# A change to a kernel

A Trainium2 kernel in raw Bass. Each change is traced through the code before it is run; then its result is given, and at the end why.

## The inputs

From the reference program:

~~~python
kernel_name = 'mk_early_fusion_d2_tok_img768_r4_1d703c'
~~~

The reference program's inputs, by name, type and shape:

~~~text
x: float32 [32, 3, 128, 128]
txt: float32 [32, 32, 192]
L0_tok_weight: float32 [192, 3, 16, 16]
L0_tok_move_bias: float32 [3]
L0_attn_Wq: float32 [192, 192]
L0_attn_bq: float32 [192]
L0_attn_Wk: float32 [192, 192]
L0_attn_bk: float32 [192]
L0_attn_Wv: float32 [192, 192]
L0_attn_bv: float32 [192]
L0_attn_Wo: float32 [192, 192]
L0_attn_bo: float32 [192]
L0_ffn_slots: float32 [64, 192]
L0_ffn_scale: float32 [64]
L0_ffn_fc1_weight: float32 [64, 192, 768]
L0_ffn_fc1_bias: float32 [64, 768]
L0_ffn_fc2_weight: float32 [64, 768, 192]
L0_ffn_fc2_bias: float32 [64, 192]
L0_ffn_norm_weight: float32 [192]
L1_attn_Wq: float32 [192, 192]
L1_attn_Wk: float32 [192, 192]
L1_attn_Wv: float32 [192, 192]
L1_ffn_Wr: float32 [192, 8]
L1_ffn_W1: float32 [8, 192, 768]
L1_ffn_b1: float32 [8, 768]
L1_ffn_W2: float32 [8, 768, 192]
L1_ffn_b2: float32 [8, 192]
~~~

## The kernel

This version passes the check below. Parts that the changes do not touch are left out, as marked.

~~~python
from contextlib import ExitStack
import itertools
import numpy as np
import concourse.bass as bass
from concourse import mybir
F32 = mybir.dt.float32
BF16 = mybir.dt.bfloat16
F32R = mybir.dt.float32r
ALU = mybir.AluOpType
ACT = mybir.ActivationFunctionType
AX = mybir.AxisListType
B = 32
T_IMG, T_TXT = 64, 32
T = T_IMG + T_TXT
D = 192
HALF = D // 2
PATCH, CIN = 16, 3
KP = CIN * PATCH * PATCH
KC = KP // 128
NH, DH = 12, 16
HH = NH // 2
# ... lines 22 to 27 stand in the diff
GS = 8
NGR = NS // GS
SC = 4
SH = NS // 2
KQ = D // 64
UNIT = 2 * KQ * F
NU = 6
PER = 4
NE = 8
NW1, NW2K = NE * F, NE * D
NW2 = FC * NW2K
# ... lines 39 to 42 left out
NTOK = B * T
# ... lines 44 to 47 left out
UNROLL = 4
def item(eng, sem, b, per=1):
    eng.wait_ge(sem, b * per + per)
def reused(eng, sem, b, depth, per=1):
    if not isinstance(b, int) or b >= depth:
        eng.wait_ge(sem, b * per - (depth - 1) * per)
def steps(eng, n, stages, unroll=UNROLL, depth=UNROLL):
    last = max(lag for _, lag in stages)
    first = -(-(last + depth) // unroll) * unroll
    for t in range(first):
        for stage, lag in stages:
            if t >= lag:
                stage(t - lag, (t - lag) % unroll)
    end = n // unroll
    with eng.Fori(first // unroll, end) as j:
        for u in range(unroll):
            for stage, lag in stages:
                stage(j * unroll + (u - lag), (u - lag) % unroll)
    for t in range(end * unroll, n + last):
        for stage, lag in stages:
            if t - lag < n:
                stage(t - lag, (t - lag) % unroll)
def few_steps(n, stages, unroll=2):
    for t in range(n + max(lag for _, lag in stages)):
        for stage, lag in stages:
            if 0 <= t - lag < n:
                stage(t - lag, (t - lag) % unroll)
# ... lines 75 to 86 left out
def build(nc, A):
    with ExitStack() as ctx:
        g = Prog(nc)
        def sem(name):
            return ctx.enter_context(nc.semaphore(name))
        def sb(name, shape, dt=F32):
            return ctx.enter_context(nc.sbuf_tensor(name, shape, dt))
        g.ident = sb("ident", [128, 128])
# ... lines 95 to 97 left out
        g.s_const = sem("s_const")
# ... lines 99 to 109 left out
        g.s_e, g.s_hi, g.s_lo, g.s_top, g.s_b1r = (sem(n) for n in ("s_e", "s_hi", "s_lo", "s_top", "s_b1r"))
        g.s_x = [sem(f"s_x{i}") for i in range(NX)]
        g.s_add = sem("s_add")
        g.s_ring = [sem(f"s_ring{i}") for i in range(NU)]
        psum = ctx.enter_context(nc.psum_tensor("psum", [128, 8, 512], F32))
        g.ps = psum
        with ExitStack() as lists:
            def small(name, shape):
                return lists.enter_context(nc.sbuf_tensor(name, shape, F32))
            with ExitStack() as layer0:
                def small0(name, shape):
                    return layer0.enter_context(nc.sbuf_tensor(name, shape, F32))
                g.ring.append(small0("ring_last", [128, UNIT])[:, :])
                g.nw = small0("nw", [T, D])
                g.slT = small0("slT", [HALF, 2, NS])
                with ExitStack() as weights:
# ... lines 126 to 132 stand in the diff
                    attention0(nc, A, g)
                soft_moe(nc, A, g)
            g.clear_sems()
            held.close()
            expert_weights(nc, g, held)
            g.lg = small("t_lg", [T, B, NE])
            g.colsum = small("t_colsum", [T, NE])
            g.iota, g.padrow = small("iota", [128, 128]), small("padrow", [128, 2])
            g.before, g.tokid = small("before", [T, T]), small("tokid", [T, B])
            g.s_rw = g.phase_sem("s_rw")
            attention1(nc, A, g)
# ... lines 144 to 146 left out
def layernorm_scale(eng_v, eng_s, g, s):
    st = g.stats
    mean, half_diff, var, sq = (g.lnt[:, i, :] for i in range(4))
    if eng_v is not None:
        v = eng_v
        v.tensor_tensor(mean, st[:, :, 1], st[:, :, 4], ALU.add).then_inc(s, 1)
        v.tensor_tensor(half_diff, st[:, :, 1], st[:, :, 4], ALU.subtract).then_inc(s, 1)
        v.tensor_tensor(var, st[:, :, 2], st[:, :, 5], ALU.add).then_inc(s, 1)
# ... lines 155 to 160 left out
        v.reciprocal(g.rstd[:, :], sq).then_inc(s, 1)
# ... lines 162 to 186 left out
def load_attention0(sp, A, g):
    w = g.a0
    sp.dma_start(w["sl"][:, :], A["slots"]).then_inc(g.s_slw, 16)
    sp.dma_start(w["sl_scale"][:, :], A["slot_scale"].unsqueeze(1)).then_inc(g.s_slw, 16)
    sp.dma_start(g.nw[:, :], A["norm_w"].unsqueeze(0).broadcast_to([T, D])).then_inc(g.s_slw, 16)
    sp.dma_start(w["wqk"][0:HALF, :, :], A["a0_wqk"][0:D, :].rearrange("(k p) n -> p k n", k=2)).then_inc(g.s_w0, 16)
    sp.dma_start(w["wqk"][HALF:HALF + 1, 1, :], A["a0_wqk"][D:D + 1, :]).then_inc(g.s_w0, 16)
    sp.dma_start(w["wv"][0:HALF, :, :], A["a0_wv"][0:D, :].rearrange("(k p) n -> p k n", k=2)).then_inc(g.s_w0, 16)
    sp.dma_start(w["wv"][HALF:HALF + 1, 1, :], A["a0_wv"][D:D + 1, :]).then_inc(g.s_w0, 16)
    sp.dma_start(w["wo"][:, :, :], A["a0_wo"].rearrange("(r p) n -> p r n", r=NG)).then_inc(g.s_w0, 16)
    sp.dma_start(w["bo"][:, :], A["a0_bo"].unsqueeze(0).broadcast_to([T, D])).then_inc(g.s_w0, 16)
    sp.dma_start(w["hmask"][:, :], A["head_mask"]).then_inc(g.s_w0, 16)
def embed(nc, A, g):
# ... lines 200 to 205 left out
    with ExitStack() as ctx:
        def sem(name):
            return g.phase_sem(name)
        def sb(name, shape, dt=F32):
            return ctx.enter_context(nc.sbuf_tensor(name, shape, dt))
# ... lines 211 to 216 left out
        ones = sb("ones_e", [128, 128])
        sf = sb("sf", [128, D])
        s_w, s_txt = sem("e_w"), sem("e_txt")
        s_x = [sem(f"e_x{c}") for c in range(NCH)]
        s_ones, s_wsign, s_wabs, s_sfps, s_sf = (sem(n) for n in ("e_ones", "e_wsign", "e_wabs", "e_sfps", "e_sf"))
        s_sign, s_row, s_edge, s_tile, s_out, s_stats, s_ln = (
            sem(n) for n in ("e_sign", "e_row", "e_edge", "e_tile", "e_out", "e_stats", "e_ln"))
        block = ctx.enter_context(nc.Block())
        @block.sync
        def _(sp):
            sp.dma_start(w_raw[:, :, :], A["tok_w"].rearrange("(k p) e -> p k e", p=128)).then_inc(s_w, 16)
            sp.dma_start(move[:, :], A["tok_move"]).then_inc(s_w, 16)
            sp.dma_start(keep[:, :], A["tok_keep"]).then_inc(s_w, 16)
# ... lines 230 to 236 left out
            sp.dma_start(g.ident[:, :], A["ident"]).then_inc(g.s_const, 16)
            load_attention0(sp, A, g)
        @block.gpsimd
        def _(pool):
            pool.memset(ones[:, :], 1.0 / KP).then_inc(s_ones, 1)
            pool.wait_ge(s_w, 48)
# ... lines 243 to 251 left out
        def _(act):
            act.wait_ge(s_w, 48)
# ... lines 254 to 261 left out
            layernorm_scale(None, act, g, s_ln)
        @block.tensor
        def _(pe):
            pe.wait_ge(s_ones, 1)
            pe.wait_ge(s_wabs, 1)
            for k in range(KC):
                mm = pe.matmul(g.ps[:, 7, 0:D], ones[:, :], w_raw[:, k, :], start=(k == 0), stop=(k == KC - 1))
# ... lines 269 to 279 left out
        def _(v):
# ... lines 281 to 284 left out
            def scale_tiles(c):
                for u in range(TPC):
                    v.wait_ge(s_tile, c * TPC + u + 1)
                    for i in range(2):
                        b = c * (2 * TPC) + 2 * u + i
                        v.tensor_tensor(g.h[0:T_IMG, bass.ds(b, 1), :],
                                        g.ps[64 * i:64 * i + 64, u, 0:D].unsqueeze(1),
                                        sf[64 * i:64 * i + 64, :].unsqueeze(1), ALU.mult).then_inc(s_out, 1)
# ... lines 293 to 297 left out
                    v.bn_stats(g.stats[:, bass.ds(c * SPC + i, 1), :].rearrange("p a s -> p (a s)"),
                               g.h[:, bass.ds(c * SPC + i, 1), :].rearrange("p a d -> p (a d)")).then_inc(s_stats, 1)
            v.wait_ge(s_stats, B)
            layernorm_scale(v, None, g, s_ln)
def attention0(nc, A, g):
    with ExitStack() as ctx:
        def sem(name):
            return g.phase_sem("a_" + name)
        def sb(name, shape, dt=F32):
            return ctx.enter_context(nc.sbuf_tensor("a_" + name, shape, dt))
        wqk, wv, wo, bo, hmask, sl, sl_scale = (
# ... lines 309 to 335 stand in the diff
        bank_qk = g.ps[0:HALF, 1, 0:4 * T].rearrange("p (m t) -> p m t", t=T)
        bank_oT = g.ps[:, 2, 0:NG * T].rearrange("p (r t) -> p r t", t=T)
# ... lines 338 to 344 stand in the diff
            for u in range(NU):
# ... lines 346 to 376 stand in the diff
            act.activation(sl_junk[:, :], sl[:, :], ACT.Square, accum_out=sl_n[:, 0:1]).then_inc(s_sl, 1)
# ... lines 378 to 383 stand in the diff
                act.activation(xT[0:HALF, i % 2, :, :],
                               bank_x[0:HALF, 0:2 * T].rearrange("p (k t) -> p k t", k=2), ACT.Copy).then_inc(s_xTs, 1)
# ... lines 386 to 393 stand in the diff
                act.activation(vv[:, i, :, 0:DH],
                               bank_x[0:T, 2 * T:2 * T + D].rearrange("p (h d) -> p h d", d=DH), ACT.Copy).then_inc(s_vs, 1)
            def exponent(b, i):
                item(act, s_sub, b)
                act.activation(p[:, i % 2, :, :], p[:, i % 2, :, :], ACT.Exp, scale=DH ** -0.5).then_inc(s_exp, 1)
            def p_copy(b, rounds):
                for r in rounds:
                    act.wait_ge(s_pTp, b * NG + r + 1)
                    reused(act, s_oTp, b, 1)
                    act.activation(pT[:, r, :, :], bank_pT[r].rearrange("p (h t) -> p h t", t=T),
                                   ACT.Copy).then_inc(s_pTs, 1)
            def p_copy_first(b, i):
# ... lines 406 to 417 stand in the diff
            def norm_input(b, i):
                reused(v, s_xTp, b, 2)
                v.tensor_scalar(xn[:, i % 2, :].unsqueeze(1), g.h[:, bass.ds(b, 1), :], g.rstd[:, bass.ds(b, 1)],
                                g.nmr[:, bass.ds(b, 1)], ALU.mult, ALU.add).then_inc(s_xn, 1)
            def residual(b, i):
                item(v, s_op, b)
                item(v, s_bo, b)
                hb = g.h[:, bass.ds(b, 1), :]
                v.tensor_tensor(hb, bank_out.unsqueeze(1), hb, ALU.add).then_inc(s_res, 1)
                v.wait_ge(s_res, b + 1)
                v.bn_stats(g.stats[:, bass.ds(b, 1), :].rearrange("p a s -> p (a s)"),
                           hb.rearrange("p a d -> p (a d)")).then_inc(s_st, 1)
            def maximum(b, i):
                item(v, s_sc, b)
                v.tensor_reduce(mx[:, i % 2, :].rearrange("p (r h) -> p r h", r=NG), scores, AX.X, ALU.max).then_inc(s_mx, 1)
            def subtract(b, i):
                item(v, s_mx, b)
                reused(v, s_pTp, b, 2, NG)
# ... lines 436 to 451 stand in the diff
            v.reciprocal(sl_n[:, 3:4], sl_n[:, 2:3]).then_inc(s_sl, 1)
            v.wait_ge(s_sl, 3)
# ... lines 454 to 460 stand in the diff
        def _(pe):
            pe.wait_ge(g.s_const, 16)
            pe.wait_ge(s_sl, 4)
            for k in range(2):
                mm = pe.transpose(slT_ps[:, k, :], sl[:, k * HALF:(k + 1) * HALF], g.ident[0:NS, 0:NS])
            mm.then_inc(s_slT, 1)
            pe.wait_ge(s_w, 7 * 16)
            pe.wait_ge(s_set, 1)
            pe.wait_ge(s_sl, 5)
            def transpose_x(b, i):
                item(pe, s_xn, b)
                reused(pe, s_vs, b, 1)
                for hf in range(2):
                    mm = pe.transpose(bank_x[0:HALF, hf * T:(hf + 1) * T], xn[:, i % 2, hf * HALF:(hf + 1) * HALF],
                                      g.ident[0:T, 0:T])
                mm.then_inc(s_xTp, 1)
            def project(b, i):
                item(pe, s_xTs, b)
                reused(pe, s_qks, b, 1)
                k = i % 2
                for m in range(4):
                    pe.matmul(bank_qk[:, m, :], wqk[0:HALF, 0, m * HALF:(m + 1) * HALF], xT[0:HALF, k, 0, :],
                              start=True, stop=False)
                    mm = pe.matmul(bank_qk[:, m, :], wqk[:, 1, m * HALF:(m + 1) * HALF], xT[:, k, 1, :],
                                   start=False, stop=True)
                mm.then_inc(s_qkp, 1)
# ... lines 487 to 499 stand in the diff
                    mm = pe.transpose(bank_pT[r][:, j * T:(j + 1) * T], p[:, i % 2, r * HG + j, :], g.ident[0:T, 0:T])
                mm.then_inc(s_pTp, 1)
# ... lines 502 to 515 stand in the diff
                reused(pe, s_res, b, 2)
                reused(pe, s_oTs, b, 1)
# ... lines 518 to 528 stand in the diff
                reused(pe, s_res, b, 1)
                for r in range(NG):
                    mm = pe.matmul(bank_out, oT[:, r, :], wo[:, r, :], start=(r == 0), stop=(r == NG - 1))
                mm.then_inc(s_op, 1)
            steps(pe, B, [(project, 1), (turn_first, 3), (score, 2), (transpose_x, 0), (attend, 3), (output, 4)])
def soft_moe(nc, A, g):
    with ExitStack() as ctx:
        def sb(name, shape, dt=F32):
            return ctx.enter_context(nc.sbuf_tensor("m_" + name, shape, dt))
        g.yT = sb("yT", [128, KQ, SH, B])
        g.combT = sb("combT", [128, B, T])
        dispatch(nc, A, g)
# ... lines 541 to 543 left out
def dispatch(nc, A, g):
# ... lines 545 to 547 left out
    with ExitStack() as ctx:
        def sem(name):
            return g.phase_sem("d_" + name)
        def sb(name, shape, dt=F32):
            return ctx.enter_context(nc.sbuf_tensor("d_" + name, shape, dt))
        u = sb("u", [T, B, D])
        junk = sb("junk", [T, D])
        xT = sb("xT", [HALF, 2, 2, 2, T])
# ... lines 556 to 566 left out
        (s_neg, s_u, s_sq, s_xTp, s_xTs, s_raw, s_ms, s_root, s_chain, s_scales, s_lg, s_lgT, s_cmx, s_csub, s_cexp,
         s_csum, s_crs, s_c, s_dmx, s_dsub, s_dexp, s_dsum, s_drs, s_d, s_dTp, s_cTp, s_dTs, s_cTs, s_yp, s_ys) = (
             sem(n) for n in ("neg", "u", "sq", "xTp", "xTs", "raw", "ms", "root", "chain", "scales", "lg", "lgT",
                              "cmx", "csub", "cexp", "csum", "crs", "c", "dmx", "dsub", "dexp", "dsum", "drs", "d",
                              "dTp", "cTp", "dTs", "cTs", "yp", "ys"))
        b_x = [g.ps[0:HALF, i, 0:4 * T].rearrange("p (b k t) -> p b k t", b=2, k=2) for i in range(2)]
# ... lines 573 to 583 left out
        def _(v):
# ... lines 585 to 589 left out
            with v.Fori(0, B // UNROLL) as j:
                for i in range(UNROLL):
                    b = j * UNROLL + i
                    v.scalar_tensor_tensor(u[:, bass.ds(b, 1), :], g.h[:, bass.ds(b, 1), :], neg_mean[:, bass.ds(b, 1)],
                                           g.nw[:, :].unsqueeze(1), ALU.add, ALU.mult).then_inc(s_u, 1)
            v.wait_ge(s_root, 1)
            v.reciprocal(in_scale[:, :], root[:, 0, :]).then_inc(s_chain, 1)
# ... lines 597 to 604 left out
            v.reciprocal(lg_scale[:, :], ss[:, :]).then_inc(s_chain, 1)
# ... lines 606 to 609 left out
            def logits(q, i):
# ... lines 611 to 614 left out
                v.tensor_reduce(cs[:, i, 0, :], lg[:, chunk(q), :], AX.X, ALU.max).then_inc(s_cmx, 1)
            def dispatch_max(q, i):
                item(v, s_lgT, q)
                v.tensor_reduce(dsm[:, i, 0, :], b_lgT, AX.X, ALU.max).then_inc(s_dmx, 1)
                item(v, s_dmx, q)
                reused(v, s_dTp, q, 2)
                v.tensor_tensor(dm[:, i, :, :], b_lgT, wide(dsm[:, i, 0, :], T), ALU.subtract).then_inc(s_dsub, 1)
            def combine_sum(q, i):
                item(v, s_cexp, q)
                v.tensor_reduce(cs[:, i, 1, :], lg[:, chunk(q), :], AX.X, ALU.add).then_inc(s_csum, 1)
                item(v, s_csum, q)
                reused(v, s_c, q, 2)
                v.reciprocal(cs[:, i, 2, :], cs[:, i, 1, :]).then_inc(s_crs, 1)
            def dispatch_sum(q, i):
                item(v, s_dexp, q)
                v.tensor_reduce(dsm[:, i, 1, :], dm[:, i, :, :], AX.X, ALU.add).then_inc(s_dsum, 1)
                item(v, s_dsum, q)
                reused(v, s_d, q, 2)
                v.reciprocal(dsm[:, i, 2, :], dsm[:, i, 1, :]).then_inc(s_drs, 1)
# ... lines 634 to 639 left out
        def _(pool):
            def combine_sub(q, i):
                item(pool, s_cmx, q)
                item(pool, s_lgT, q)
                pool.tensor_tensor(lg[:, chunk(q), :], lg[:, chunk(q), :], wide(cs[:, i, 0, :], NS),
                                   ALU.subtract).then_inc(s_csub, 1)
# ... lines 646 to 654 left out
        def _(act):
            act.wait_ge(s_ms, 1)
            act.activation(root[:, 0, :], t_ms[:, :], ACT.Sqrt).then_inc(s_root, 1)
            def x_copy(q, i):
                item(act, s_xTp, q)
                reused(act, s_raw, q, 2)
                act.activation(xT[:, i % 2, :, :, :], b_x[i % 2], ACT.Copy).then_inc(s_xTs, 1)
# ... lines 662 to 676 left out
            def turned_copy(q, i):
                item(act, s_cTp, q)
                act.activation(g.combT[:, chunk(q), :], b_cT, ACT.Copy).then_inc(s_cTs, 1)
            def y_copy(q, i):
                item(act, s_yp, q)
                act.activation(g.yT[:, :, :, chunk(q)].rearrange("p k s b -> p b k s"), b_y,
                               ACT.Copy).then_inc(s_ys, 1)
            few_steps(NQ, [(dispatch_exp, 1), (combine_exp, 1), (turned_copy, 2), (y_copy, 3)])
        @block.tensor
        def _(pe):
            def transpose_x(q, i):
# ... lines 688 to 693 left out
                mm.then_inc(s_xTp, 1)
# ... lines 695 to 720 left out
            def gather(q, i):
                item(pe, s_dTs, q)
                reused(pe, s_ys, q, 1)
                for b in range(CH):
                    for k in range(KQ):
                        for r in range(2):
                            mm = pe.matmul(b_y[64 * r:64 * r + 64, b, k, :], u[:, q * CH + b, 64 * k:64 * k + 64],
                                           dT[:, i, b, SH * r:SH * (r + 1)], start=True, stop=True,
                                           tile_position=(0, 64 * r))
# ... lines 730 to 732 left out
def slot_ffn(nc, A, g):
    with ExitStack() as ctx:
        def sem(name):
            return g.phase_sem("f_" + name)
        def sb(name, shape, dt=F32):
            return ctx.enter_context(nc.sbuf_tensor("f_" + name, shape, dt))
# ... lines 739 to 744 left out
        s_b1, s_b2, s_h1, s_hid_a, s_hid_v, s_hTp, s_hb, s_gelu, s_y2p, s_y2s = (
            sem(n) for n in ("b1", "b2", "h1", "hid_a", "hid_v", "hTp", "hb", "gelu", "y2p", "y2s"))
        s_y2 = [sem(f"y2_{i}") for i in range(2)]
# ... lines 748 to 752 left out
        def _(sp):
            sp.dma_start(b1[:, :, :, :], A["slot_b1"].rearrange("p (g k c) -> p g k c", g=NGR, k=NCK)).then_inc(s_b1, 16)
            for u in range(NU, NGR * PER):
# ... lines 756 to 761 left out
                if u == NU:
                    sp.dma_start(g.y2[NS:2 * NS, :, :], A["fc2_b"].unsqueeze(1).broadcast_to([NS, B, D])).then_inc(s_b2, 16)
            sp.wait_ge(s_b2, 16)
        @block.scalar
        def _(act):
            def evacuate(gr):
                for n in range(2):
# ... lines 769 to 771 left out
                    act.activation(hid[:, 0, n * N2:(n + 1) * N2], b_h[n][0], ACT.Copy).then_inc(s_hid_a, 1)
# ... lines 773 to 791 left out
        def _(v):
# ... lines 793 to 798 left out
            def add_bias(gr):
# ... lines 800 to 820 left out
        def _(pe):
            def landed(u):
                pe.wait_ge(g.s_ring[u % NU], 16 * (u // NU + 1))
            def first(gr):
# ... lines 825 to 830 left out
                for n in range(2):
                    for k in range(KQ):
                        for c in range(SC):
                            for r in range(2):
                                rows = slice(64 * r, 64 * r + 64)
# ... lines 836 to 867 left out
def combine(nc, A, g):
    NB = 8
    with ExitStack() as ctx:
        def sem(name):
            return g.phase_sem("c_" + name)
        s_mm, s_res, s_st, s_ln = (sem(n) for n in ("mm", "res", "st", "ln"))
        block = ctx.enter_context(nc.Block())
        @block.tensor
        def _(pe):
            for b in range(B):
                if b >= NB:
                    pe.wait_ge(s_res, b - NB + 1)
                pe.matmul(g.ps[0:T, b % NB, 0:D], g.combT[:, b, :], g.y2[:, b, :], start=True, stop=True).then_inc(s_mm, 1)
        @block.vector
        def _(v):
            for b in range(B + 1):
                if b < B:
                    v.wait_ge(s_mm, b + 1)
                    v.tensor_tensor(g.h[:, b, :], g.ps[0:T, b % NB, 0:D], g.h[:, b, :], ALU.add).then_inc(s_res, 1)
                if b >= 1:
                    v.wait_ge(s_res, b)
                    v.bn_stats(g.stats[:, b - 1, :], g.h[:, b - 1, :]).then_inc(s_st, 1)
            v.wait_ge(s_st, B)
# ... lines 891 to 894 left out
def attention1(nc, A, g):
    with ExitStack() as ctx:
        def sem(name):
            return g.phase_sem("b_" + name)
        def sb(name, shape, dt=F32):
            return ctx.enter_context(nc.sbuf_tensor("b_" + name, shape, dt))
# ... lines 901 to 904 left out
        mask = sb("mask", [T, T])
        xn = sb("xn", [T, 2, D])
        xT = sb("xT", [HALF, 2, 2, T])
        vv = sb("vv", [T, 4, D])
# ... lines 909 to 912 left out
        pT = sb("pT", [T, 2, T])
        sc = sb("sc", [T, 4, 4])
# ... lines 915 to 917 left out
        ones = sb("ones", [HALF, T])
        s_keep, s_hTp, s_hTs, s_gp, s_gs, s_ones, s_cs = (
            sem(n) for n in ("keep", "hTp", "hTs", "gp", "gs", "ones", "cs"))
        (s_w, s_xn, s_xTp, s_xTs, s_qk, s_v, s_vs, s_ra, s_rot, s_rTp, s_rTs, s_sc, s_msk, s_mx, s_nm, s_exp, s_rs,
         s_pTp, s_pTs, s_o, s_res, s_st, s_ln) = (sem(n) for n in (
# ... lines 923 to 938 left out
        def _(sp):
            sp.dma_start(wqkv[:, :, :], A["a1_wqkv"].rearrange("(k p) n -> p k n", k=2)).then_inc(s_w, 16)
            sp.dma_start(cos[:, :], A["rope_cos"]).then_inc(s_w, 16)
            sp.dma_start(sin[:, :], A["rope_sin"]).then_inc(s_w, 16)
            sp.dma_start(nsin[:, :], A["rope_nsin"]).then_inc(s_w, 16)
            sp.dma_start(mask[:, :], A["causal"]).then_inc(s_w, 16)
            sp.dma_start(wr[:, :, :], A["moe_wr"].rearrange("(k p) e -> p k e", k=2)).then_inc(s_w, 16)
            sp.dma_start(g.iota[:, :], A["iota"]).then_inc(g.s_rw, 16)
            sp.dma_start(g.padrow[:, :], A["padrow"]).then_inc(g.s_rw, 16)
            sp.dma_start(g.before[:, :], A["before"]).then_inc(g.s_rw, 16)
            sp.dma_start(g.tokid[:, :], A["tokid"]).then_inc(g.s_rw, 16)
            sp.dma_start(g.flat[:, 0:NW], A["moe_w"]).then_inc(g.s_e, 16)
        @block.vector
        def _(v):
            v.wait_ge(s_w, 6 * 16)
            def norm_input(b, i):
                reused(v, s_xTp, b, 2)
                v.tensor_scalar(xn[:, i % 2, :].unsqueeze(1), g.h[:, bass.ds(b, 1), :], g.rstd[:, bass.ds(b, 1)],
                                g.nmr[:, bass.ds(b, 1)], ALU.mult, ALU.add).then_inc(s_xn, 1)
# ... lines 958 to 966 left out
            def soften(b, i):
# ... lines 968 to 972 left out
                v.tensor_reduce(sc[:, i, 0:1], p[:, k, :], AX.X, ALU.max).then_inc(s_mx, 1)
                item(v, s_mx, b)
                v.tensor_scalar(sc[:, i, 1:2], sc[:, i, 0:1], -SCALE, None, ALU.mult).then_inc(s_nm, 1)
            def inverse(b, i):
                item(v, s_exp, b)
                v.reciprocal(sc[:, i, 3:4], sc[:, i, 2:3]).then_inc(s_rs, 1)
            def residual(b, i):
# ... lines 980 to 983 left out
                v.scalar_tensor_tensor(hn[:, i, :].unsqueeze(1), b_o.unsqueeze(1), sc[:, i, 3:4], g.h[:, bass.ds(b, 1), :],
                                       ALU.mult, ALU.add).then_inc(s_res, 1)
            def statistics(b, i):
                item(v, s_res, b)
                v.bn_stats(g.stats[:, bass.ds(b, 1), :].rearrange("p a s -> p (a s)"), hn[:, i, :]).then_inc(s_st, 1)
            def gate_copy(b, i):
                item(v, s_gp, b)
                v.tensor_copy(g.lg[:, bass.ds(b, 1), :], b_g.unsqueeze(1)).then_inc(s_gs, 1)
# ... lines 992 to 1015 left out
        def _(act):
            def x_copy(b, i):
                item(act, s_xTp, b)
                reused(act, s_v, b, 2)
                act.activation(xT[:, i % 2, :, :], b_x, ACT.Copy).then_inc(s_xTs, 1)
            def r_copy(b, i):
                item(act, s_rTp, b)
                reused(act, s_sc, b, 2)
                act.activation(qkT[:, i % 2, :, :], b_rT, ACT.Copy).then_inc(s_rTs, 1)
            def p_copy(b, i):
                item(act, s_pTp, b)
                reused(act, s_o, b, 2)
                act.activation(pT[:, i % 2, :], b_pT, ACT.Copy).then_inc(s_pTs, 1)
            def v_copy(b, i):
                item(act, s_v, b)
                reused(act, s_o, b, 4)
                act.activation(vv[:, i, :], b_v, ACT.Copy).then_inc(s_vs, 1)
            def exponent(b, i):
                item(act, s_nm, b)
                reused(act, s_res, b, 4)
                act.activation(p[:, i % 2, :], p[:, i % 2, :], ACT.Exp, scale=SCALE, bias=sc[:, i, 1:2],
                               accum_out=sc[:, i, 2:3]).then_inc(s_exp, 1)
            def h_copy(b, i):
                item(act, s_hTp, b)
                reused(act, s_gp, b, 2)
                act.activation(hT[:, i % 2, :, :], b_hT, ACT.Copy).then_inc(s_hTs, 1)
            def split_high(b, i):
# ... lines 1043 to 1045 left out
                if 0 <= n < len(g.pieces):
                    _, full, hi, _ = g.pieces[n]
                    act.activation(hi, full, ACT.Copy).then_inc(g.s_hi, 1)
            def tail_top(b, i):
                n = b - SPLIT_AT
                if 0 <= n < len(g.pieces) and g.pieces[n][0]:
                    _, _, hi, lo = g.pieces[n]
                    act.wait_ge(g.s_lo, n + 1)
                    act.activation(lo[0:64], hi[0:64].bitcast(F32), ACT.Copy).then_inc(g.s_top, 1)
# ... lines 1055 to 1059 left out
        def _(pe):
            pe.wait_ge(s_w, 6 * 16)
            pe.wait_ge(s_ones, 1)
# ... lines 1063 to 1065 left out
            def transpose_x(b, i):
# ... lines 1067 to 1070 left out
                mm.then_inc(s_xTp, 1)
            def transpose_qk(b, i):
# ... lines 1073 to 1076 left out
                mm.then_inc(s_rTp, 1)
            def transpose_p(b, i):
                item(pe, s_exp, b)
                reused(pe, s_pTs, b, 1)
                pe.transpose(b_pT, p[:, i % 2, :], g.ident[0:T, 0:T]).then_inc(s_pTp, 1)
# ... lines 1082 to 1092 left out
            def score(b, i):
# ... lines 1094 to 1097 left out
                mm.then_inc(s_sc, 1)
            def attend(b, i):
# ... lines 1100 to 1102 left out
                pe.matmul(b_o, pT[:, i % 2, :], vv[:, i, :], start=True, stop=True).then_inc(s_o, 1)
# ... lines 1104 to 1118 left out
def route(nc, A, g):
    with ExitStack() as ctx:
        def sem(name):
            return g.phase_sem("r1_" + name)
        def sb(name, shape, dt=F32):
            return ctx.enter_context(nc.sbuf_tensor("r1_" + name, shape, dt))
        iota, padrow, before, tokid = g.iota, g.padrow, g.before, g.tokid
        ones = sb("ones", [T, 256])
        key = sb("key", [T, B, NE])
        oh = sb("oh", [T, 2, B, NE])
        both = sb("both", [T, B, NE])
# ... lines 1130 to 1145 left out
        s_b1, s_b1h, s_b1l = sem("b1"), sem("b1h"), sem("b1l")
# ... lines 1147 to 1154 left out
        s_h, s_zero, s_norm, s_tab = (sem(n) for n in ("h", "zero", "norm", "tab"))
        s_ones, s_v, s_d, s_ex, s_both, s_pre, s_occ, s_info, s_ohp, s_part, s_chi, s_clo, s_list = (
            sem(n) for n in ("ones", "v", "d", "ex", "both", "pre", "occ", "info", "ohp", "part", "chi", "clo", "list"))
# ... lines 1158 to 1163 left out
        def _(sp):
# ... lines 1165 to 1169 left out
            rows = A["xtab"][0:NTOK, :].rearrange("(b t) d -> t b d", t=T)
            for q in range(4):
                sp.wait_ge(s_norm, (q + 1) * B // 4)
                part = slice(q * B // 4, (q + 1) * B // 4)
                sp.dma_start(rows[:, part, 0:D], g.h[:, part, :]).then_inc(s_tab, 16)
                sp.dma_start(rows[:, part, D:DX], g.h[:, part, 2 * 64:D]).then_inc(s_tab, 16)
# ... lines 1176 to 1178 left out
        def _(pool):
            pool.memset(ones[:, :], 1.0).then_inc(s_ones, 1)
            pool.memset(zero[:, :], 0.0).then_inc(s_zero, 1)
            pool.wait_ge(s_b1h, 1)
            pool.tensor_tensor(b1_lo[:, :], b1s[:, :], b1_hi[:, :].bitcast(F32), ALU.subtract).then_inc(s_b1l, 1)
            pool.wait_ge(s_b1l, 1)
            pool.wait_ge(g.s_lo, len(g.pieces))
            pool.wait_ge(g.s_top, sum(p[0] for p in g.pieces))
# ... lines 1187 to 1190 left out
            for q in range(NP):
# ... lines 1192 to 1196 left out
                pool.tensor_tensor(info[:, q % 2, :, 3, :], occ, c_lo[:, q // half, cols].bitcast(F32).unsqueeze(
                    2).broadcast_to([T, PART, NTILES]), ALU.mult).then_inc(s_info, 1)
        @block.scalar
        def _(act):
# ... lines 1201 to 1203 left out
            act.activation(b1_hi[:, :], b1s[:, :], ACT.Copy).then_inc(s_b1h, 1)
            act.wait_ge(s_h, 16)
            with act.Fori(0, B // UNROLL) as j:
                for i in range(UNROLL):
                    hb = g.h[:, bass.ds(j * UNROLL + i, 1), :]
                    act.activation(hb, hb, ACT.Identity, scale=g.rstd[:, bass.ds(j * UNROLL + i, 1)],
                                   bias=g.nmr[:, bass.ds(j * UNROLL + i, 1)]).then_inc(s_norm, 1)
            act.wait_ge(s_tab, 10 * 16)
            for _, full, hi, _ in g.late_pieces:
                act.activation(hi, full, ACT.Copy).then_inc(g.s_hi, 1)
        @block.vector
        def _(v):
            done = [0]
            def link(ins):
                done[0] += 1
                ins.then_inc(s_v, 1)
# ... lines 1220 to 1222 left out
            v.wait_ge(g.s_rw, 64)
            v.wait_ge(s_ones, 1)
# ... lines 1225 to 1238 left out
            v.tensor_tensor(ex[:, :], m[:, 1, :], m[:, 0, :], ALU.subtract).then_inc(s_d, 1)
# ... lines 1240 to 1273 left out
            v.tensor_tensor(c_lo[:, :, :], c[:, :, :], c_hi[:, :, :].bitcast(F32), ALU.subtract).then_inc(s_clo, 1)
# ... lines 1275 to 1296 left out
        def _(pe):
# ... lines 1298 to 1300 left out
            pe.matmul(b_cnt, ones[:, 0:T], flat, start=True, stop=True).then_inc(s_pre, 1)
# ... lines 1302 to 1308 left out
def expert_tiles(nc, A, g):
    with ExitStack() as ctx:
        def sem(name):
            return g.phase_sem("x_" + name)
        def sb(name, shape, dt=F32):
            return ctx.enter_context(nc.sbuf_tensor("x_" + name, shape, dt))
# ... lines 1315 to 1324 left out
        (s_b2, s_mem, s_one, s_lo_v, s_xTp, s_xh, s_xl, s_h1, s_r0, s_r1, s_hTp, s_hh, s_hl, s_y, s_ya, s_ys) = (
            sem(n) for n in ("b2", "mem", "one", "lo_v", "xTp", "xh", "xl", "h1", "r0", "r1", "hTp", "hh", "hl", "y", "ya",
# ... lines 1327 to 1337 left out
        def _(sp):
            sp.dma_start(b2[:, :, :], A["moe_b2"].unsqueeze(0).broadcast_to([128, NE, D])).then_inc(s_b2, 16)
        @block.gpsimd
        def _(pool):
# ... lines 1342 to 1345 left out
            for t in range(NTILES + 4):
                if t < NTILES:
                    if t >= NX:
                        pool.wait_ge(s_xTp, t - NX + 1)
# ... lines 1350 to 1352 left out
                if t == NX - 1:
                    for n in on_pool:
                        pool.wait_ge(g.s_hi, n_early + n + 1)
                        _, full, hi, lo = g.late_pieces[n]
                        pool.tensor_tensor(lo, full, hi.bitcast(F32), ALU.subtract).then_inc(g.s_lo, 1)
# ... lines 1358 to 1367 left out
        def _(act):
            def x_copy(i, u):
                item(act, s_xTp, i)
                reused(act, s_h1, i, 1, 2)
                act.activation(x_hi[:, :, :], b_x, ACT.Copy).then_inc(s_xh, 1)
# ... lines 1373 to 1376 left out
            def turn_copy(i, u):
                reused(act, s_y, i, 1)
                for n in range(2):
                    act.wait_ge(s_hTp, i * 2 + n + 1)
                    act.activation(h_hi[:, 3 * n:3 * n + 3, :], b_hT[n], ACT.Copy).then_inc(s_hh, 1)
            def weigh(i, u):
                item(act, s_ya, i)
                act.activation(ys[:, u % 2, :], ys[:, u % 2, :], ACT.Copy,
                               scale=g.cw[:, bass.ds(i, 1)]).then_inc(s_ys, 1)
            steps(act, NTILES, [(relu, 1), (x_copy, 0), (turn_copy, 1), (weigh, 2)])
        @block.vector
        def _(v):
            for n in on_vector:
                v.wait_ge(g.s_hi, n_early + n + 1)
                _, full, hi, lo = g.late_pieces[n]
                v.tensor_tensor(lo, full, hi.bitcast(F32), ALU.subtract).then_inc(s_lo_v, 1)
            v.wait_ge(s_b2, 16)
            def x_rest(i, u):
                item(v, s_xh, i)
                v.tensor_tensor(x_lo[:, 0, :], b_x[:, 0, :], x_hi[:, 0, :].bitcast(F32), ALU.subtract)
                v.tensor_tensor(x_lo[0:64, 1, :], b_x[0:64, 1, :], x_hi[0:64, 1, :].bitcast(F32),
                                ALU.subtract).then_inc(s_xl, 1)
# ... lines 1399 to 1402 left out
            def turn_rest(i, u):
                for n in range(2):
                    v.wait_ge(s_hh, i * 2 + n + 1)
                    v.tensor_tensor(h_lo[:, 3 * n:3 * n + 3, :], b_hT[n], h_hi[:, 3 * n:3 * n + 3, :].bitcast(F32),
                                    ALU.subtract).then_inc(s_hl, 1)
            def add_bias(i, u):
# ... lines 1409 to 1416 left out
        def _(pe):
# ... lines 1418 to 1427 left out
            def transpose_x(i, u):
# ... lines 1429 to 1433 left out
                for k in range(2):
                    mm = pe.transpose(b_x[:, k, :], xg[:, u, k * 128:(k + 1) * 128], g.ident[:, :])
                mm.then_inc(s_xTp, 1)
            def first(i, u):
# ... lines 1438 to 1441 left out
                for n in range(2):
                    for m, (x, k, w, rows) in enumerate(terms):
                        mm = pe.matmul(b_h[n], x[0:rows, k, :], weights(w, rows, e, slice(n * N2, (n + 1) * N2)),
                                       start=(m == 0), stop=(m == len(terms) - 1))
                    mm.then_inc(s_h1, 1)
            def turn(i, u):
# ... lines 1448 to 1450 left out
                for n in range(2):
                    for k in range(3):
                        c = 3 * n + k
                        mm = pe.transpose(b_hT[n][:, k, :], hid[:, c * 128:(c + 1) * 128], g.ident[:, :])
                    mm.then_inc(s_hTp, 1)
            def second(i, u):
# ... lines 1457 to 1461 left out
                for k in range(FC):
                    pe.wait_ge(s_hl, i * 2 + k // 3 + 1)
                    for m, (h, w) in enumerate(((h_hi, g.w_lo[k]), (h_hi, g.w_hi[k]), (h_lo, g.w_hi[k]))):
                        mm = pe.matmul(b_y[u % 2], h[:, k, :], weights(w, 128, e, slice(0, D)),
                                       start=(k == 0 and m == 0), stop=(k == FC - 1 and m == 2))
                mm.then_inc(s_y, 1)
            steps(pe, NTILES, [(pick, 0), (transpose_x, 0), (second, 2), (turn, 1), (first, 0)])
def lay_out(i):
    a = {k: np.asarray(v) for k, v in i.items()}
    x = a["x"]
    xs = np.zeros_like(x)
    xs[:, :, 1:, 1:] = x[:, :, :-1, :-1]
    n = 128 // PATCH
    xs = xs.reshape(B, CIN, n, PATCH, n, PATCH).transpose(3, 5, 1, 0, 2, 4).reshape(KC, 128, B * n * n)
    w = a["L0_tok_weight"].transpose(2, 3, 1, 0).reshape(KP, D)
    kw = (np.arange(KP) // CIN) % PATCH
    q = {
        "x_patches": xs,
        "txt": a["txt"],
        "tok_w": w,
# ... lines 1482 to 1488 stand in the diff
        "a0_bo": a["L0_attn_bo"],
    }
    q.update({"norm_w": a["L0_ffn_norm_weight"], "slots": a["L0_ffn_slots"], "slot_scale": a["L0_ffn_scale"],
              "fc2_b": a["L0_ffn_fc2_bias"]})
    w1 = a["L0_ffn_fc1_weight"].reshape(2, NGR, 2, 2, KQ, 64, F)
    q["slot_w1"] = w1.transpose(1, 2, 0, 5, 3, 4, 6).reshape(2 * NGR, 128, UNIT)
    w2 = a["L0_ffn_fc2_weight"].reshape(2, NGR, SC, FC, 128, D)
    q["slot_w2"] = w2.transpose(1, 0, 4, 2, 3, 5).reshape(2 * NGR, 128, UNIT)
    q["slot_b1"] = a["L0_ffn_fc1_bias"].reshape(2, NGR, SC, FC, 128).transpose(4, 1, 0, 3, 2).reshape(128, NS * FC)
    theta = np.float32(10000.0) ** (-2.0 * np.arange(D // 2, dtype=np.float32) / np.float32(D))
    angle = np.arange(T, dtype=np.float32)[:, None] * theta[None, :].astype(np.float32)
    cos, sin = np.cos(angle).astype(np.float32), np.sin(angle).astype(np.float32)
    q["rope_cos"] = np.tile(np.repeat(cos, 2, axis=1), (1, 2))
    q["rope_sin"] = np.tile(sin, (1, 2))
    q["rope_nsin"] = -q["rope_sin"]
    q["causal"] = np.where(np.tril(np.ones((T, T), bool)), 0.0, -1e30).astype(np.float32)
    q["a1_wqkv"] = np.concatenate([a["L1_attn_Wq"], a["L1_attn_Wk"], a["L1_attn_Wv"]], 1)
    q.update({"moe_wr": a["L1_ffn_Wr"], "moe_b1": a["L1_ffn_b1"], "moe_b2": a["L1_ffn_b2"]})
    w1, w2 = a["L1_ffn_W1"].transpose(1, 0, 2).reshape(D, NW1), a["L1_ffn_W2"]
    q["moe_w"] = np.concatenate([w1[:128], np.concatenate([w1[128:], w1[128:]], 0),
                                 w2.reshape(NE, FC, 128, D).transpose(2, 1, 0, 3).reshape(128, NW2)], 1)
    q["iota"] = np.tile(np.arange(128, dtype=np.float32), (128, 1))
    pad = NTOK + np.arange(128, dtype=np.float32)
    q["padrow"] = np.stack([pad, -pad], 1)
# ... lines 1513 to 1519 stand in the diff
    A = {k: nc.dram_tensor(f"in_{k}", v.shape, mybir.dt.from_np(v.dtype), kind="ExternalInput").ap()
         for k, v in arrays.items()}
    A["out"] = nc.dram_tensor("out_h", (NTOK + 128, D), F32, kind="ExternalOutput").ap()
    A["xtab"] = nc.dram_tensor("xtab", (NTOK + 128, DX), F32, kind="Internal").ap()
    return A
def kernel(**inputs):
    import concourse.bacc as bacc
    from concourse.bass_utils import run_bass_kernel_spmd as run
    arrays = lay_out(inputs)
    nc = bacc.Bacc("TRN2", target_bir_lowering=False, num_devices=1)
    build(nc, declare(nc, arrays))
    r = run(nc, [{f"in_{k}": v for k, v in arrays.items()}], core_ids=[0])
    return r.results[0]["out_h"][:NTOK].reshape(B, T, D)
~~~

## The check

Each version is built for the chip and then run in the instruction-level simulator with its race detector on. The run must end, and the outputs must be finite and agree with the reference within bounds. A version can fail by a data race, a semaphore race, a deadlock, NaN or inf, wrong values, a read of memory that it has not written, or a refusal by the build. The simulator fills memory that was never written with NaN and refuses most reads of bytes that still belong to an earlier tile.

## Change 1, to the kernel above

~~~diff
--- before.py
+++ after.py
@@ -22,6 +22,9 @@
 HPAD = 32
 HG = 128 // HPAD
 NG = NH // HG
+SUMS_LANE = [DH + lane % DH for lane in range(HPAD)]
+def head_at(r, s):
+    return HH * (s // 2) + 2 * r + s % 2
 NS = 64
 F = 768
 FC = F // 128
@@ -126,7 +129,7 @@
                     def weight(name, shape):
                         return weights.enter_context(nc.sbuf_tensor("a_" + name, shape, F32))
                     g.a0 = dict(wqk=weight("wqk", [HALF + 1, 2, 2 * D]), wv=weight("wv", [HALF + 1, 2, D]),
-                                wo=weight("wo", [128, NG, D]), bo=weight("bo", [T, D]), hmask=weight("hmask", [HALF, HH]),
+                                wo=weight("wo", [128, NG, D]), bo=weight("bo", [T, D]), hmask=weight("hmask", [HALF, 2]),
                                 sl=weight("sl", [NS, D]), sl_scale=weight("sl_scale", [NS, 1]))
                     g.s_w0, g.s_slw = g.phase_sem("a_w"), g.phase_sem("a_slw")
                     embed(nc, A, g)
@@ -309,27 +312,23 @@
             g.a0[n] for n in ("wqk", "wv", "wo", "bo", "hmask", "sl", "sl_scale"))
         xn = sb("xn", [T, 2, D])
         xT = sb("xT", [HALF + 1, 2, 2, T])
-        qk = sb("qk", [HALF, 2, 4, T])
-        kb = sb("kb", [HALF, 2, 2, HH, T])
+        qT = sb("qT", [HALF, 2, 2, T])
+        kT = sb("kT", [HALF, 2, 2, 2, T])
         vv = sb("vv", [T, 4, NH, HPAD])
         p = sb("p", [T, 2, NH, T])
         pT = sb("pT", [T, NG, HG, T])
         oT = sb("oT", [128, NG, T])
-        rw = sb("rw", [T, 2, NH, HPAD])
-        rT = sb("rT", [128, NG, T])
-        ones = sb("ones", [T, NH])
+        sums = sb("sums", [128, NG, T])
         sl_junk = sb("sl_junk", [NS, D])
         sl_n = sb("sl_n", [NS, 4])
         mx = sb("mx", [T, 2, NH])
-        sm = sb("sm", [T, 2, NH])
-        rs = sb("rs", [T, 2, NH])
         s_w, s_slw = g.s_w0, g.s_slw
-        s_set, s_vset, s_ones = sem("set"), sem("vset"), sem("ones")
-        s_xn, s_bo, s_xTp, s_xTs, s_qkp, s_vp, s_qks, s_vs, s_kb = (
-            sem(n) for n in ("xn", "bo", "xTp", "xTs", "qkp", "vp", "qks", "vs", "kb"))
-        s_sc, s_mx, s_sub, s_exp, s_sum, s_rs, s_rw = (sem(n) for n in ("sc", "mx", "sub", "exp", "sum", "rs", "rw"))
-        s_pTp, s_pTs, s_rTp, s_rTs, s_oTp, s_oTs, s_op, s_res, s_st, s_ln = (
-            sem(n) for n in ("pTp", "pTs", "rTp", "rTs", "oTp", "oTs", "op", "res", "st", "ln"))
+        s_set, s_vset = sem("set"), sem("vset")
+        s_xn, s_bo, s_xTp, s_xTs, s_qkp, s_vp, s_qks, s_vs = (
+            sem(n) for n in ("xn", "bo", "xTp", "xTs", "qkp", "vp", "qks", "vs"))
+        s_sc, s_mx, s_sub, s_exp, s_sum = (sem(n) for n in ("sc", "mx", "sub", "exp", "sum"))
+        s_pTp, s_pTs, s_oTp, s_oTs, s_op, s_res, s_st, s_ln = (
+            sem(n) for n in ("pTp", "pTs", "oTp", "oTs", "op", "res", "st", "ln"))
         s_sl, s_slroot, s_slT = (sem(n) for n in ("sl", "slroot", "slT"))
         slT_ps = g.ps[0:HALF, 7, 0:2 * NS].rearrange("p (k s) -> p k s", k=2)
         bank_x = g.ps[:, 0, :]
@@ -338,7 +337,6 @@
         bank_out = g.ps[0:T, 2, NG * T:NG * T + D]
         scores = g.ps[0:T, 3:6, 0:HG * T].rearrange("p r (h t) -> p r h t", t=T)
         bank_pT = [g.ps[0:T, 6 + r % 2, 0:HG * T] for r in range(NG)]
-        bank_rT = g.ps[:, 7, 0:NG * T].rearrange("p (r t) -> p r t", t=T)
         block = ctx.enter_context(nc.Block())
         @block.sync
         def _(sp):
@@ -346,31 +344,15 @@
                 load_unit(sp, A, g, u)
         @block.gpsimd
         def _(pool):
-            pool.memset(ones[:, :], 1.0).then_inc(s_ones, 1)
-            pool.memset(vv[:, :, :, :], 0.0).then_inc(s_vset, 1)
-            pool.wait_ge(s_ones, 1)
+            pool.memset(vv[:, :, :, :], 1.0).then_inc(s_vset, 1)
+            pool.wait_ge(s_vset, 1)
             pool.memset(xT[HALF:HALF + 1, :, 1, :], 1.0).then_inc(s_set, 1)
             pool.wait_ge(s_w, 7 * 16)
             def add_bias(b, i):
                 item(pool, s_xn, b)
                 hb = g.h[:, bass.ds(b, 1), :]
                 pool.tensor_tensor(hb, hb, bo[:, :].unsqueeze(1), ALU.add).then_inc(s_bo, 1)
-            def block_diagonal(b, i):
-                item(pool, s_qks, b)
-                reused(pool, s_sc, b, 2)
-                k = i % 2
-                for hf in range(2):
-                    ins = pool.tensor_tensor(
-                        kb[:, k, hf, :, :], qk[:, k, 2 + hf, :].unsqueeze(1).broadcast_to([HALF, HH, T]),
-                        hmask[:, :].unsqueeze(2).broadcast_to([HALF, HH, T]), ALU.mult)
-                ins.then_inc(s_kb, 1)
-            def widen(b, i):
-                item(pool, s_rs, b)
-                reused(pool, s_rTp, b, 2)
-                k = i % 2
-                pool.tensor_tensor(rw[:, k, :, :], rs[:, k, :].unsqueeze(2).broadcast_to([T, NH, HPAD]),
-                                   ones[:, :].unsqueeze(2).broadcast_to([T, NH, HPAD]), ALU.mult).then_inc(s_rw, 1)
-            steps(pool, B, [(add_bias, 0), (widen, 3), (block_diagonal, 1)])
+            steps(pool, B, [(add_bias, 0)])
         @block.scalar
         def _(act):
             act.wait_ge(s_slw, 48)
@@ -378,6 +360,7 @@
             act.wait_ge(s_sl, 1)
             act.activation(sl_n[:, 1:2], sl_n[:, 0:1], ACT.Sqrt).then_inc(s_slroot, 1)
             act.wait_ge(s_vset, 1)
+            act.wait_ge(s_w, 7 * 16)
             def x_copy(b, i):
                 item(act, s_xTp, b)
                 reused(act, s_vp, b, 2)
@@ -386,8 +369,10 @@
             def qk_copy(b, i):
                 item(act, s_qkp, b)
                 reused(act, s_sc, b, 2)
-                reused(act, s_kb, b, 2)
-                act.activation(qk[:, i % 2, :, :], bank_qk, ACT.Copy).then_inc(s_qks, 1)
+                act.activation(qT[:, i % 2, :, :], bank_qk[:, 0:2, :], ACT.Copy)
+                for par in range(2):
+                    ins = act.activation(kT[:, i % 2, :, par, :], bank_qk[:, 2:4, :], ACT.Copy, scale=hmask[:, par:par + 1])
+                ins.then_inc(s_qks, 1)
             def v_copy(b, i):
                 item(act, s_vp, b)
                 reused(act, s_oTp, b, 4)
@@ -406,12 +391,8 @@
                 p_copy(b, (0, 1))
             def p_copy_last(b, i):
                 p_copy(b, (2,))
-            def r_copy(b, i):
-                item(act, s_rTp, b)
-                reused(act, s_oTs, b, 1)
-                act.activation(rT[:, :, :], bank_rT, ACT.Copy).then_inc(s_rTs, 1)
-            steps(act, B, [(exponent, 3), (qk_copy, 1), (v_copy, 1), (p_copy_first, 3), (x_copy, 0), (p_copy_last, 3),
-                           (r_copy, 3)])
+            steps(act, B, [(exponent, 3), (qk_copy, 1), (v_copy, 1), (p_copy_first, 3), (x_copy, 0),
+                           (p_copy_last, 3)])
             layernorm_scale(None, act, g, s_ln)
         @block.vector
         def _(v):
@@ -436,16 +417,14 @@
                 v.tensor_tensor(p[:, i % 2, :, :].rearrange("p (r h) t -> p r h t", r=NG), scores,
                                 mx[:, i % 2, :].rearrange("p (r h) -> p r h", r=NG).unsqueeze(3).broadcast_to([T, NG, HG, T]),
                                 ALU.subtract).then_inc(s_sub, 1)
-            def row_sum(b, i):
-                item(v, s_exp, b)
-                v.tensor_reduce(sm[:, i % 2, :], p[:, i % 2, :, :], AX.X, ALU.add).then_inc(s_sum, 1)
-                item(v, s_sum, b)
-                v.reciprocal(rs[:, i % 2, :], sm[:, i % 2, :]).then_inc(s_rs, 1)
             def divide(b, i):
                 item(v, s_oTp, b)
-                item(v, s_rTs, b)
+                v.stream_shuffle(sums[:, :, :], bank_oT, SUMS_LANE).then_inc(s_sum, 1)
+                v.wait_ge(s_sum, 2 * b + 1)
+                v.reciprocal(sums[:, :, :], sums[:, :, :]).then_inc(s_sum, 1)
+                v.wait_ge(s_sum, 2 * b + 2)
                 reused(v, s_op, b, 1)
-                v.tensor_tensor(oT[:, :, :], bank_oT, rT[:, :, :], ALU.mult).then_inc(s_oTs, 1)
+                v.tensor_tensor(oT[:, :, :], bank_oT, sums[:, :, :], ALU.mult).then_inc(s_oTs, 1)
             v.wait_ge(s_slroot, 1)
             v.tensor_scalar(sl_n[:, 2:3], sl_n[:, 1:2], EPS, None, ALU.max).then_inc(s_sl, 1)
             v.wait_ge(s_sl, 2)
@@ -454,7 +433,7 @@
             v.tensor_scalar(sl[:, :], sl[:, :], sl_n[:, 3:4], sl_scale[:, 0:1], ALU.mult, ALU.mult).then_inc(s_sl, 1)
             v.wait_ge(s_slT, 1)
             v.tensor_copy(g.slT[:, :, :], slT_ps).then_inc(s_sl, 1)
-            steps(v, B, [(divide, 4), (row_sum, 3), (residual, 5), (norm_input, 0), (maximum, 2), (subtract, 2)])
+            few_steps(B, [(divide, 4), (residual, 5), (norm_input, 0), (maximum, 2), (subtract, 2)], UNROLL)
             v.wait_ge(s_st, B)
             layernorm_scale(v, None, g, s_ln)
         @block.tensor
@@ -487,13 +466,14 @@
                 pe.matmul(bank_x[0:T, 2 * T:2 * T + D], xT[0:HALF, k, 0, :], wv[0:HALF, 0, :], start=True, stop=False)
                 pe.matmul(bank_x[0:T, 2 * T:2 * T + D], xT[:, k, 1, :], wv[:, 1, :], start=False, stop=True).then_inc(s_vp, 1)
             def score(b, i):
-                item(pe, s_kb, b)
+                item(pe, s_qks, b)
                 reused(pe, s_sub, b, 1)
-                k = i % 2
-                q = [qk[:, k, hf, :] for hf in range(2)]
-                for hf, h0, n, r, c in ((0, 0, 4, 0, 0), (0, 4, 2, 1, 0), (1, 0, 2, 1, 2), (1, 2, 4, 2, 0)):
-                    mm = pe.matmul(g.ps[0:T, 3 + r, c * T:(c + n) * T], q[hf],
-                                   kb[:, k, hf, h0:h0 + n, :].rearrange("p h t -> p (h t)"), start=True, stop=True)
+                for hf in range(2):
+                    for r in range(NG):
+                        rows = slice(HPAD * r, HPAD * r + HPAD)
+                        mm = pe.matmul(g.ps[0:T, 3 + r, 2 * hf * T:2 * (hf + 1) * T], qT[rows, i % 2, hf, :],
+                                       kT[rows, i % 2, hf, :, :].rearrange("p a t -> p (a t)"), start=True, stop=True,
+                                       tile_position=(HPAD * r, 0))
                 mm.then_inc(s_sc, 1)
             def turn(b, i, r):
                 for j in range(HG):
@@ -502,14 +482,13 @@
             def values(b, i, r):
                 pe.wait_ge(s_pTs, b * NG + r + 1)
                 for j in range(HG):
-                    mm = pe.matmul(bank_oT[HPAD * j:HPAD * (j + 1), r, :], vv[:, i, r * HG + j, :], pT[:, r, j, :],
+                    mm = pe.matmul(bank_oT[HPAD * j:HPAD * (j + 1), r, :], vv[:, i, head_at(r, j), :], pT[:, r, j, :],
                                    start=True, stop=True, tile_position=(0, HPAD * j))
                 return mm
             def turn_first(b, i):
                 item(pe, s_exp, b)
                 reused(pe, s_pTs, b, 1, NG)
                 turn(b, i, 0)
-                reused(pe, s_rTs, b, 1)
                 turn(b, i, 1)
             def attend(b, i):
                 item(pe, s_vs, b)
@@ -518,11 +497,6 @@
                 values(b, i, 0)
                 turn(b, i, 2)
                 values(b, i, 1)
-                pe.wait_ge(s_rw, b + 1)
-                for r in range(NG):
-                    mm = pe.transpose(bank_rT[:, r, :], rw[:, i % 2, r * HG:(r + 1) * HG, :].rearrange("p h w -> p (h w)"),
-                                      g.ident[0:T, 0:T])
-                mm.then_inc(s_rTp, 1)
                 values(b, i, 2).then_inc(s_oTp, 1)
             def output(b, i):
                 item(pe, s_oTs, b)
@@ -1482,7 +1456,7 @@
         "tok_move": np.tile(a["L0_tok_move_bias"], KP // CIN).reshape(KC, 128).T,
         "tok_keep": (kw != 0).astype(np.float32).reshape(KC, 128).T,
         "ident": np.eye(128, dtype=np.float32),
-        "head_mask": np.kron(np.eye(HH), np.ones((DH, 1))).astype(np.float32),
+        "head_mask": np.kron(np.ones((HH // 2, 1)), np.kron(np.eye(2), np.ones((DH, 1)))).astype(np.float32),
         "a0_wqk": np.concatenate([np.concatenate([a["L0_attn_Wq"], a["L0_attn_Wk"]], 1),
                                   np.concatenate([a["L0_attn_bq"], a["L0_attn_bk"]])[None]], 0),
         "a0_wv": np.concatenate([a["L0_attn_Wv"], a["L0_attn_bv"][None]], 0),
@@ -1513,7 +1487,7 @@
     q["before"] = np.triu(np.ones((T, T), np.float32), 1)
     q["tokid"] = (np.arange(T)[:, None] + T * np.arange(B)[None, :]).astype(np.float32)
     wo = np.zeros((NH, HPAD, D), np.float32)
-    wo[:, :DH] = a["L0_attn_Wo"].reshape(NH, DH, D)
+    wo[:, :DH] = a["L0_attn_Wo"].reshape(NH, DH, D)[[head_at(r, s) for r in range(NG) for s in range(HG)]]
     q["a0_wo"] = wo.reshape(NH * HPAD, D)
     return {k: np.ascontiguousarray(v) for k, v in q.items()}
 def declare(nc, arrays):
~~~

### Trace

1. Hunks in order.
- Adds `SUMS_LANE` (32 entries, `16 + lane % 16`) and `head_at`.
- `hmask` shrinks to [96, 2].
- `qk`, `kb`, `rw`, `rT`, `ones`, `sm`, `rs` go; `qT` [96,2,2,96], `kT` [96,2,2,2,96], `sums` [128,3,96] come. `s_ones`, `s_kb`, `s_rs`, `s_rw`, `s_rTp`, `s_rTs` go.
- `bank_rT` (bank 7) goes.
- Pool: `vv` filled with 1.0, wait on `s_vset`; `block_diagonal` and `widen` go.
- ScalarE: waits `s_w` ≥ 112.
- `qk_copy`: three reads of bank 1, into `qT` and `kT`, scale from `hmask`.
- `r_copy` goes.
- VectorE: `row_sum` goes; `divide` shuffles bank 2 into `sums`, inverts, multiplies; `s_sum` counts 2 per batch.
- VectorE loop becomes `few_steps`.
- `score`: six row-tiled matmuls into banks 3 to 5, waiting on `s_qks`.
- `values` uses `head_at(r, j)`.
- `turn_first` loses `reused(pe, s_rTs, b, 1)`; `attend` loses the `rw` transposes.
- Host: new `head_mask`; `wo` permuted.

2. Head order. Rows 32r..32r+31 of half hf hold heads 6hf+2r and 6hf+2r+1. `head_mask` row p is one in column (p // 16) % 2, so `kT[rows, k, hf, par, :]` keeps head 6hf+2r+par alone. The output lands in bank 3+r at columns 192hf + 96par, slot s = 2hf+par. `head_at(r, s)` = 6(s//2)+2r+s%2 is the same head: r=0 gives 0,1,6,7; r=1 gives 2,3,8,9; r=2 gives 4,5,10,11. `values` and the rows of `a0_wo` use the same map, so the twelve heads line up.

3. Sums. `v_copy` writes `vv[:, i, :, 0:DH]`; columns 16..31 stay 1.0. Partitions 32j+16..32j+31 of `bank_oT` then hold the column sums of `pT[:, r, j, :]`. A 32-way permute with lane → 16 + lane % 16 gives each of the 32 lanes a sum. Lanes 0..15 become o/sum, lanes 16..31 become 1, and those meet the zero rows `wo[:, DH:]`. Each sum is at least 1 after the max subtraction, so the reciprocal is finite. The mask is read as the source lane per output lane, the only reading that fits repeated entries.

4. Legality of `stream_shuffle`. It runs on VectorE with one PSUM input, fp32, and an SBUF output. The Trainium skill, "VectorE: DVE Perf Modes", lists `STREAM_SHUFFLE` with a rate for PSUM operands and describes a 32-way permute. Input and output both start at partition 0 and span 128, so no data changes quadrant. The multiply has one PSUM input, `bank_oT`, and one SBUF input, `sums`.

5. Row tiles. Do two row tiles write one bank? Tile r writes bank 3+r only, for hf = 0 and 1. Operand start partitions 0, 32, 64 match `tile_position=(HPAD * r, 0)`; the output starts at partition 0. The Trainium skill, "TensorE: Matmul & The Clock Gate", states that matmuls start and end in program order, so `s_sc` on the sixth covers all. The second `start=True` in a bank clears bits, not data, and neither matmul accumulates; columns 0..383 are all written.

6. `qk_copy`. `hmask` is one of seven DMAs on `g.s_w0` (wqk 2, wv 2, wo, bo, hmask), so `act.wait_ge(s_w, 7 * 16)` means it has landed. The three activations write disjoint bytes: `qT`, `kT[..., 0, :]`, `kT[..., 1, :]`. Only the third increments `s_qks`. Does that cover the first two? The Trainium skill, "PSUM — Partial Sum Buffer", calls the ScalarE queue strict FIFO and says an engine-attached increment fires on completion; the three share one pipeline with no dependency among them, so the third completing stands for the group. Slot reuse: `reused(act, s_sc, b, 2)` waits `s_sc` ≥ b−1, score b−2 done. The dropped `s_kb` wait guarded a Pool reader that no longer exists. Bank 1 is rewritten after `reused(pe, s_qks, b, 1)`.

7. Waits removed from bank 7. `turn(b, i, 1)` writes bank 7 and no longer waits on `s_rTs`. Its remaining reader is `p_copy` round 1; `reused(pe, s_pTs, b, 1, NG)` waits `s_pTs` ≥ 3b: b=1 gives 3, b=31 gives 93, all copies of b−1. The earlier `slT_ps` read is covered by `pe.wait_ge(s_sl, 5)`. `turn(b, i, 2)` rewrites bank 6 after `values(b, i, 0)` waited `s_pTs` ≥ 3b+1.

8. Accesses to `p` without `row_sum`. `subtract(b)` rewrites slot b%2 after `reused(v, s_pTp, b, 2, NG)`, 3b−3, the turns of b−2, which followed `item(pe, s_exp, b-2)`. `mx` slot b%2 was read by `subtract(b-2)`; `maximum(b)` waits `s_sc` ≥ b+1, and score b waited `s_sub` ≥ b. Both chains stand without the removed stage.

9. `divide` and bank 2. `s_sum`: b=0 waits 1, 2; b=15 waits 31, 32; b=31 waits 63, 64. One engine increments, each increment awaited before the next. Does shuffle b overwrite `sums` while multiply b−1 reads it? `item(v, s_oTp, b)` follows `attend(b)`, which has `reused(pe, s_oTs, b, 1)`, `s_oTs` ≥ b; that closes it. Can the shuffle read bank 2 while TensorE writes it? It now precedes `reused(v, s_op, b, 1)`. TensorE step t runs attend(t−3), then output(t−4): output(b−1) comes after attend(b).

10. That order opens a conflict. At step b+3 `attend(b)` increments `s_oTp` to b+1, then `output(b-1)` writes `bank_out`, `g.ps[0:T, 2, 288:480]`, three matmuls after `item(pe, s_oTs, b-1)` (already met) and `reused(pe, s_res, b-1, 1)` (`s_res` ≥ b−1, already met by `reused(pe, s_res, b, 2)` in attend). VectorE's `divide(b)` waits only `s_oTp` ≥ b+1 before reading `g.ps[:, 2, 0:288]`. In the old code the only read of bank 2 in `divide` stood after `reused(v, s_op, b, 1)`, `s_op` ≥ b, output(b−1) done. The new shuffle stands before it.

11. Does VectorE program order supply the wait? Step t runs divide(t−4), then residual(t−5). Before divide(b) at t=b+4, the last residual is residual(b−2) at t=b+3, waiting `s_op` ≥ b−1: output(b−2) only. Later stages of that step: maximum(b+1) waits `s_sc` ≥ b+2, score(b+1), issued at TensorE step b+3 before attend(b). Nothing reaches output(b−1). For b=1: shuffle(1) is released by `s_oTp` = 2, and output(0) issues right after that matmul, on bank 2, quadrants 0 to 2. The columns are disjoint, but step 6's page on PSUM counts disjoint columns of one bank and quadrant as a collision between TensorE and VectorE. b=0 has no earlier output; b=1 through 31 all conflict.

12. Rest. Pool's wait on `s_vset` is met by its own memset. SBUF use shrinks. No wait names a removed semaphore in the printed lines, and no new wait closes a cycle.

13. Weighing. Indices, sums and legality hold. The one fault found is the unordered pair in bank 2: `v.stream_shuffle(sums[:, :, :], bank_oT, SUMS_LANE)` for batch b against the matmuls of `output(b-1)`, absent any ordering from b=1 on. The forecast is a PSUM bank conflict reported as a data race; a pass needs the conflict to go unreported because the columns differ.

Verdict before the run: it fails with a data race (chance of passing: 22 in 100).

### Result

The version failed with a data race.

~~~text
PsumBankConflict: PSUM bank conflict (core 0): DVE READ(psum) and the earlier PE WRITE(psum) both use PSUM bank 2, partitions 0-31, and nothing orders them: the earlier instruction is PE instruction #223 and engine DVE is only synchronized with PE instructions through #220.
Prior Instruction I-1724 :  PE Matmult out=[dt.float32@psum_set+1312:[[4096, 96], [1, 192]]] in=[dt.float32@a_wo_set+384:[[576, 128], [1, 192]], dt.float32@a_oT_set+192:[[288, 128], [1, 96]]] start_tensor_calc=False stop_tensor_calc=True tile_size=(128, 128) tile_position=(0, 0)  update:S[a_op]++1
Current Instruction I-974 : DVE StreamShuffle wait:S[a_oTp]>=2 out=[dt.float32@a_sums_set:[[288, 128], [1, 288]]] in=[dt.float32@psum_set+1024:[[4096, 128], [1, 288]]] mask=(16, 17, 18, 19, 20, 21, 22, 23, 24, 25, 26, 27, 28, 29, 30, 31, 16, 17, 18, 19, 20, 21, 22, 23, 24, 25, 26, 27, 28, 29, 30, 31)  update:S[a_sum]++1
~~~

## Trying a fix

Steps 10 and 11 found this: I-974 is the shuffle of `divide(1)`, released by `s_oTp` ≥ 2, PE #220; I-1724, PE #223, is the last matmul of `output(0)`, bank 2, offset 1312. The existing `s_op` wait must precede the shuffle; the multiply stays covered.

~~~diff
--- before.py
+++ after.py
@@ -420,9 +420,9 @@
             def divide(b, i):
                 item(v, s_oTp, b)
+                reused(v, s_op, b, 1)
                 v.stream_shuffle(sums[:, :, :], bank_oT, SUMS_LANE).then_inc(s_sum, 1)
                 v.wait_ge(s_sum, 2 * b + 1)
                 v.reciprocal(sums[:, :, :], sums[:, :, :]).then_inc(s_sum, 1)
                 v.wait_ge(s_sum, 2 * b + 2)
-                reused(v, s_op, b, 1)
                 v.tensor_tensor(oT[:, :, :], bank_oT, sums[:, :, :], ALU.mult).then_inc(s_oTs, 1)
             v.wait_ge(s_slroot, 1)
~~~

Before shuffle b, `s_op` ≥ b puts `output(b-1)` behind VectorE; `output(b)` and `attend(b+1)` wait for `s_oTs`, which follows the multiply. No cycle arises: `output(b-1)` needs only `divide(b-1)` and `residual(b-2)`, both earlier on VectorE. The remaining risk is a fault hidden so far, in the shuffle's lanes or the tiled scores, which the first run never compared with the reference; the trace's index checks make that less likely. Chance of passing: 88 in 100.

The patched version passed the check.

The run confirms the cure: with `reused(v, s_op, b, 1)` above the shuffle, outputs agree with the reference; it was not run on a chip. Given up: the shuffle and reciprocal of batch b can no longer overlap `output(b-1)`. The forecast's "needs only `divide(b-1)` and `residual(b-2)`" is false: in TensorE's queue `output(b-1)` also follows `attend(b)`, for which `divide(b)` already waits, so still no cycle arises. No other printed place needs the mend.

## Why change 1 failed

The rule is on the PSUM page that step 6 names: two engines on one bank and quadrant collide even at disjoint columns. The check applied it to this pair: the message names bank 2, partitions 0-31.

In the original kernel the only read of bank 2 in `divide`, the multiply, stood behind `reused(v, s_op, b, 1)`.

A chip would be harmed when the two overlap: that page reports `PSUM_COLLISION`, status 1004, and mostly wrong data for the colliding reader (not run).

The trace in hindsight. Steps 9 to 11 decided it, and they hold. Step 10 saw the shuffle standing before `reused(v, s_op, b, 1)`, and step 11 named the pair reported.

The doubt in step 13 is settled: the pair is reported although its columns of the bank are disjoint. No second fault showed. Step 3 inferred the direction of the shuffle mask from its repeated entries. Step 6 inferred from the FIFO queue that one `s_qks` increment on the third activation covers all three. The patched version keeps both, and the `score` row tiles of step 5, so the simulator accepts them; on the chip they are not run.

To carry over. When a change adds or moves an access to PSUM in a pipeline stage, list every tensor that shares that bank in the same 32-partition quadrants. Check that the access is ordered, before or after, against each access to them by another engine, not only against those to its own columns.
